# A change to a kernel

A Trainium2 kernel in Tile for eight cores. Each change is traced through the code before it is run; then its result is given, and at the end why.

## The kernel

This version passes the check below.

~~~python
import math
import numpy as np
import concourse.bass as bass
from concourse import mybir
BF = mybir.dt.bfloat16
F32 = mybir.dt.float32
I32 = mybir.dt.int32
AF = mybir.ActivationFunctionType
ALU = mybir.AluOpType
AX = mybir.AxisListType
EPS = 1e-5
D = 128
NH = 8
NE = 8
SAFE_W = 34.0 / math.sqrt(D)
def input_shard_spec():
    return {
        "L0_attn_x": (("core_a", "core_b"), None, None),
        "L0_attn_Wq": (None, "hbm"),
        "L0_attn_Wk": (None, "hbm"),
        "L0_attn_Wv": (None, "hbm"),
        "L0_attn_Wproj": ("hbm", None),
    }
def _slope(h):
    return 2.0 ** (-0.5 * (h + 1))
def _groups(slot):
    if slot < 2:
        return [(j, j + 1, 128 * j + 64) for j in range(4)]
    return [(0, 2, 128), (2, 4, 384)]
def _bias_columns():
    cols = {}
    for h in range(4):
        for i in range(4):
            for (j0, j1, ref) in _groups(h):
                if j1 > i:
                    cols.setdefault((h, 128 * i - ref), len(cols))
    return cols
BCOLS = _bias_columns()
NB = len(BCOLS)
def _tables():
    import ml_dtypes
    p = np.arange(128, dtype=np.float64)
    t = np.zeros((8, 128, NB + 16 + 8), np.float32)
    for r in range(8):
        for (h, delta), c in BCOLS.items():
            t[r, :, c] = _slope(h + 8 * (r % 2)) * (p + delta)
        for i in range(4):
            for h in range(4, 8):
                f = np.exp(_slope(h + 8 * (r % 2)) * (p + 128 * i - 256)).astype(np.float32)
                t[r, :, NB + 4 * i + h - 4] = f.astype(ml_dtypes.bfloat16).astype(np.float32)
        for h in range(8):
            t[r, :, NB + 16 + h] = _slope(h + 8 * (r % 2))
    return t
def _const_matrices():
    c = np.zeros((128, 2, 128), np.float32)
    for R in range(8):
        for q in range(16):
            for j in range(2):
                c[R * 16 + q, j, j * 64 + (R // 2) * 16 + q] = 1.0
    return c
def kernel(tc, ins, outs):
    nc = tc.nc
    import ml_dtypes
    x, Wq, Wk, Wv, Wp = (ins["L0_attn_" + n] for n in ("x", "Wq", "Wk", "Wv", "Wproj"))
    out = outs[0]
    nc.scalar.preload_act_table_set("natural_log_exp_and_others")
    pid = nc.sync.partition_id()
    cmat_d = nc.inline_tensor(_const_matrices().astype(ml_dtypes.bfloat16), name="cmat_d")
    tab_d = nc.inline_tensor(_tables(), name="tab_d")
    groups = [list(range(8))]
    with (
        tc.sbuf_pool(name="const", bufs=1) as cp,
        tc.sbuf_pool(name="wts", bufs=1) as wp,
        tc.sbuf_pool(name="work", bufs=2) as sp,
        tc.sbuf_pool(name="small", bufs=4) as sm,
        tc.psum_pool(name="ps", bufs=2) as ps,
    ):
        cm = cp.tile([128, 2, 128], BF, name="cm")
        xs = cp.tile([128, 4, 512], BF, name="xs")
        wqs = wp.tile([128, 4, 1024], BF, name="wqs")
        wks = wp.tile([128, 4, 1024], BF, name="wks")
        wvs = wp.tile([128, 4, 1024], BF, name="wvs")
        wps = wp.tile([128, 8, 512], BF, name="wps")
        rwb = cp.tile([128, 3, 128], BF, name="rwb")
        tab = cp.tile([128, NB + 24], F32, name="tab")
        xr = x[0].rearrange("(a p) c -> p a c", p=128)
        nc.sync.dma_start(out=xs[:, 0:2], in_=xr[:, 0:2])
        for i, n in enumerate(("q_rms_w", "k_rms_w", "subln_w")):
            nc.gpsimd.dma_start(out=rwb[:, i, :], in_=ins["L0_attn_" + n].rearrange("(o p) -> o p", o=1).broadcast_to([128, 128]))
        def load(t, w, c0, c1):
            nc.sync.dma_start(out=t[:, :, c0:c1], in_=w.rearrange("(a p) c -> p a c", p=128)[:, :, c0:c1])
        load(wqs, Wq, 0, 256)
        load(wks, Wk, 0, 256)
        load(wvs, Wv, 0, 512)
        nc.sync.dma_start(out=tab[:], in_=tab_d[bass.ds(pid, 1)].rearrange("o p c -> (o p) c"))
        load(wqs, Wq, 256, 512)
        load(wks, Wk, 256, 512)
        load(wvs, Wv, 512, 1024)
        nc.sync.dma_start(out=xs[:, 2:4], in_=xr[:, 2:4])
        load(wqs, Wq, 512, 1024)
        load(wks, Wk, 512, 1024)
        nc.sync.dma_start(out=wps[:], in_=Wp.rearrange("(h p) c -> p h c", p=128))
        nc.sync.dma_start(out=cm[:], in_=cmat_d[:])
        wr = cp.tile([128, 4, 8], BF, name="wr")
        nc.sync.dma_start(out=wr[:], in_=ins["L0_ffn_w_router"].rearrange("(a p) e -> p a e", p=128))
        wfc, wpj = [], []
        for e in range(NE):
            f = wp.tile([128, 4, 512], BF, name=f"wfc{e}")
            nc.sync.dma_start(out=f[:], in_=ins["L0_ffn_w_fc"][e].rearrange("(a p) d -> p a d", p=128))
            g = wp.tile([128, 4, 512], BF, name=f"wpj{e}")
            nc.sync.dma_start(out=g[:], in_=ins["L0_ffn_w_proj"][e].rearrange("(a p) d -> p a d", p=128))
            wfc.append(f)
            wpj.append(g)
        msel = (cm[:, 0], cm[:, 1])
        onest = cp.tile([128, 128], BF, name="onest")
        nc.gpsimd.memset(onest[:], 1.0)
        identt = cp.tile([128, 128], BF, name="identt")
        nc.gpsimd.affine_select(out=identt[:], in_=onest[:], pattern=[[1, 128]], compare_op=ALU.is_equal, fill=0.0, base=0, channel_multiplier=-1)
        ident, ones = identt[:], onest[:]
        wab = cp.tile([128, 128], F32, name="wab")
        nc.vector.tensor_mul(wab[:], rwb[:, 0], rwb[:, 1])
        wmx = cp.tile([128, 1], F32, name="wmx")
        nc.vector.tensor_reduce(wmx[:], wab[:], AX.X, ALU.max, apply_absolute_value=True)
        unsafe = cp.tile([1, 1], I32, name="unsafe")
        nc.vector.tensor_scalar(unsafe[:], wmx[0:1, :], SAFE_W, None, ALU.is_gt)
        safe = cp.tile([128, 1], F32, name="safe")
        nc.vector.tensor_scalar(safe[:], wmx[:], SAFE_W, None, ALU.is_le)
        wjunk = cp.tile([128, 128], F32, name="wjunk")
        wqk0 = cp.tile([128, 1], F32, name="wqk0")
        nc.vector.tensor_tensor_reduce(wjunk[:], wab[:], ident, 1.0 / math.sqrt(D), 0.0, ALU.mult, ALU.add, wqk0[:])
        subw0 = cp.tile([128, 1], F32, name="subw0")
        nc.vector.tensor_tensor_reduce(wjunk[:], rwb[:, 2], ident, 1.0, 0.0, ALU.mult, ALU.add, subw0[:])
        wqk = cp.tile([128, 1], F32, name="wqk")
        nc.vector.tensor_mul(wqk[:], wqk0[:], safe[:])
        subw = cp.tile([128, 1], F32, name="subw")
        nc.vector.tensor_mul(subw[:], subw0[:], safe[:])
        iota8 = cp.tile([128, 8], F32, name="iota8")
        nc.gpsimd.iota(iota8[:], pattern=[[1, 8]], base=0, channel_multiplier=0, allow_small_or_imprecise_dtypes=True)
        xT = [cp.tile([128, 4, 256], BF, name=f"xT{p}") for p in range(2)]
        def xtrans(p):
            for cc_ in range(2):
                tp = ps.tile([128, 2, 2, 128], BF, name="tp", tag="S")
                for c in range(2):
                    for o in range(2):
                        nc.tensor.transpose(tp[:, c, o, :], xs[:, 2 * p + o, (2 * cc_ + c) * 128 : (2 * cc_ + c) * 128 + 128], ident)
                (nc.vector.tensor_copy if cc_ else nc.scalar.copy)(xT[p][:, 2 * cc_ : 2 * cc_ + 2, :], tp.rearrange("p c o t -> p c (o t)"))
        vx = cp.tile([128, 4, NH, 129], BF, name="vx")
        nc.gpsimd.memset(vx[:, :, 0:4, 128:129], 1.0)
        vfac = tab[:, NB : NB + 16].rearrange("p (i h) -> p i h", i=4)
        nc.gpsimd.tensor_copy(vx[:, :, 4:8, 128], vfac)
        khT = [cp.tile([128, 2, 512], BF, name=f"kh{u}") for u in range(4)]
        rkk = [cp.tile([128, 2, 4], F32, name=f"rk{u}") for u in range(4)]
        yT = [[cp.tile([128, 2, 256], BF, name=f"yT{p}{u}") for u in range(4)] for p in range(2)]
        everys = [cp.tile([128, 8, 512], BF, name=f"every{pc}") for pc in range(2)]
        st = {}
        def Q(n):
            p, u = divmod(n, 4)
            qp = ps.tile([128, 2, 256], F32, name="qp", tag="q", bufs=1)
            for o in range(2):
                for k in range(4):
                    nc.tensor.matmul(qp[:, o], wqs[:, k, (2 * u + o) * 128 : (2 * u + o) * 128 + 128], xT[p][:, k, :], start=k == 0, stop=k == 3)
            q2 = sp.tile([128, 2, 256], BF, name="q2")
            nc.scalar.activation(q2[:], qp[:], AF.Square)
            st["q", n] = qp, q2
        def K(n):
            p, u = divmod(n, 4)
            ts = slice(256 * p, 256 * p + 256)
            kp = ps.tile([128, 2, 256], F32, name="kp", tag="kv")
            for o in range(2):
                for k in range(4):
                    nc.tensor.matmul(kp[:, o], wks[:, k, (2 * u + o) * 128 : (2 * u + o) * 128 + 128], xT[p][:, k, :], start=k == 0, stop=k == 3)
            kh = khT[u][:, :, ts]
            nc.vector.tensor_copy(kh, kp[:])
            k2 = sp.tile([128, 2, 256], BF, name="k2")
            nc.vector.tensor_mul(k2[:], kh, kh)
            st["k", n] = k2
        def SS(n):
            qp, q2 = st.pop(("q", n))
            ss = ps.tile([128, 2, 256], F32, name="ss", tag="ss", bufs=1)
            nc.tensor.matmul(ss[:], ones, q2[:], start=True, stop=True)
            lq = sp.tile([128, 2, 256], F32, name="lq")
            nc.scalar.activation(lq[:], ss[:], AF.Ln, bias=EPS, scale=1.0 / D)
            rq = sp.tile([128, 2, 256], F32, name="rq")
            nc.scalar.activation(rq[:], lq[:], AF.Exp, scale=-0.5)
            qh = sp.tile([128, 2, 256], BF, name="qh")
            nc.vector.scalar_tensor_tensor(qh[:], qp[:], wqk[:], rq[:], ALU.mult, ALU.mult)
            st["qh", n] = qh
        def KS(n):
            p, u = divmod(n, 4)
            k2 = st.pop(("k", n))
            ks = ps.tile([128, 2, 2], F32, name="ks", tag="ss", bufs=1)
            for o in range(2):
                for i in range(2):
                    nc.tensor.matmul(ks[:, o, i : i + 1], k2[:, o, i * 128 : i * 128 + 128], ones[:, 0:1], start=True, stop=True)
            lk = sm.tile([128, 2, 2], F32, name="lk")
            nc.scalar.activation(lk[:], ks[:], AF.Ln, bias=EPS, scale=1.0 / D)
            nc.scalar.activation(rkk[u][:, :, 2 * p : 2 * p + 2], lk[:], AF.Exp, scale=-0.5)
        def V(p, g, o):
            i = 2 * p + o
            vp = ps.tile([128, 4, 128], F32, name="vp", tag="kv")
            for k in range(4):
                nc.tensor.matmul(vp[:], xT[p][:, k, o * 128 : o * 128 + 128], wvs[:, k, g * 512 : g * 512 + 512], start=k == 0, stop=k == 3)
            if g == 0:
                (nc.vector.tensor_copy if p else nc.scalar.copy)(vx[:, i, 0:4, 0:128], vp[:])
            else:
                nc.vector.tensor_tensor(vx[:, i, 4:8, 0:128], vp[:], vfac[:, i].unsqueeze(2).broadcast_to([128, 4, 128]), ALU.mult)
        def S(n, o, b):
            p, u = divmod(n, 4)
            h, qh = 2 * u + o, st["qh", n]
            sps = ps.tile([128, 2, 256], F32, name="sps", tag="S")
            pt = sp.tile([128, 2, 256], BF, name=f"pt{b}")
            diag = b == p
            for ii in range(2):
                i, f = 2 * b + ii, ii if diag else 0
                nc.tensor.matmul(sps[:, ii, 0 : 256 - 128 * f], khT[u][:, o, i * 128 : i * 128 + 128], qh[:, o, 128 * f : 256], start=True, stop=True)
            for ii in range(2):
                i, f = 2 * b + ii, ii if diag else 0
                w = 256 - 128 * f
                rk = rkk[u][:, o, i : i + 1]
                if h >= 4:
                    nc.scalar.activation(pt[:, ii, 0:w], sps[:, ii, 0:w], AF.Exp, scale=rk)
                else:
                    for (j0, j1, ref) in _groups(h):
                        a, e = max(j0, i, 2 * p), min(j1, 2 * p + 2)
                        if a >= e:
                            continue
                        col = BCOLS[(h, 128 * i - ref)]
                        sl = slice(128 * (a - 2 * p - f), 128 * (e - 2 * p - f))
                        nc.scalar.activation(pt[:, ii, sl], sps[:, ii, sl], AF.Exp, bias=tab[:, col : col + 1], scale=rk)
            if diag:
                nc.gpsimd.affine_select(out=pt[:, :, 0:128], in_=pt[:, :, 0:128], pattern=[[0, 2], [1, 128]], compare_op=ALU.is_ge, fill=0.0, base=0, channel_multiplier=-1)
            st["pt", n, o, b] = pt
        def PV(n, o):
            p, u = divmod(n, 4)
            h = 2 * u + o
            if o == 0:
                st["y1", n] = sp.tile([128, 2, 2, 128], BF, name="y1"), sm.tile([128, 4], F32, name="sq")
            y1, sq = st["y1", n]
            yp = ps.tile([128, 2, 129], F32, name="yp", tag="y", bufs=1)
            for jo in range(2):
                j = 2 * p + jo
                for i in range(j + 1):
                    f = i % 2 if i // 2 == p else 0
                    c0 = 128 * (jo - f)
                    nc.tensor.matmul(yp[:, jo, :], st["pt", n, o, i // 2][:, i % 2, c0 : c0 + 128], vx[:, i, h, :], start=i == 0, stop=i == j)
            rl = sm.tile([128, 2], F32, name="rl")
            nc.vector.reciprocal(rl[:], yp[:, :, 128])
            nc.vector.tensor_tensor(y1[:, o], yp[:, :, 0:128], rl[:].unsqueeze(2).broadcast_to([128, 2, 128]), ALU.mult)
            for jo in range(2):
                junk = sp.tile([128, 128], BF, name="junk")
                c = 2 * o + jo
                nc.vector.tensor_tensor_reduce(junk[:], y1[:, o, jo], y1[:, o, jo], 1.0, 0.0, ALU.mult, ALU.add, sq[:, c : c + 1])
        def N(n):
            y1, sq = st.pop(("y1", n))
            ly = sm.tile([128, 4], F32, name="ly")
            nc.scalar.activation(ly[:], sq[:], AF.Ln, bias=EPS, scale=1.0 / D)
            ry = sm.tile([128, 4], F32, name="ry")
            nc.scalar.activation(ry[:], ly[:], AF.Exp, scale=-0.5)
            yn = sp.tile([128, 4, 128], BF, name="yn")
            nc.gpsimd.tensor_tensor(yn[:], y1.rearrange("p o j d -> p (o j) d"), ry[:].unsqueeze(2).broadcast_to([128, 4, 128]), ALU.mult)
            st["yn", n] = yn
        def T(n):
            p, u = divmod(n, 4)
            yn = st.pop(("yn", n))
            tp = ps.tile([128, 512], BF, name="tp", tag="misc", bufs=1)
            for c in range(4):
                nc.tensor.transpose(tp[:, c * 128 : c * 128 + 128], yn[:, c, :], ident)
            nc.vector.tensor_scalar(yT[p][u].rearrange("p o t -> p (o t)"), tp[:], subw[:], None, ALU.mult)
        parts = [cp.tile([128, 2, 512], BF, name=f"part{pc}") for pc in range(2)]
        recvs = [cp.tile([128, 2, 512], BF, name=f"recv{pc}") for pc in range(2)]
        def PJ(pc, o):
            pp = ps.tile([128, 512], F32, name="pp", tag="kv")
            for h in range(NH):
                nc.tensor.matmul(pp[:], yT[pc][h // 2][:, h % 2, o * 128 : o * 128 + 128], wps[:, h, :], start=h == 0, stop=h == NH - 1)
            nc.vector.scalar_tensor_tensor(parts[pc][:, o, :], xs[:, 2 * pc + o, :], 0.5, pp[:], ALU.mult, ALU.add)
        def exchange(pc, between):
            recv = recvs[pc]
            with tc.collective(replica_groups=groups, shared_outs=[recv[:]], sems=1) as cc:
                inc = cc.remote_dma_broadcast_einops(recv[:], parts[pc][:], remote_sem=cc.sems[0], rearrange="R (S q) a f -> S (R q) a f")
                between()
                cc.wait_inc(cc.sems[0], inc, acquire=[recv[:]])
        x1f, wtok, x1Ts = {}, {}, {}
        def R1(pc):
            recv = recvs[pc]
            xp = ps.tile([128, 512], F32, name="xp", tag="y", bufs=1)
            for j in range(2):
                nc.tensor.matmul(xp[:], msel[j], recv[:, j, :], start=j == 0, stop=j == 1)
            x1 = cp.tile([128, 512], F32, name=f"x1_{pc}")
            x1b = sp.tile([128, 512], BF, name="x1b")
            layernorm(nc, sm, xp, [(nc.vector, x1b[:]), (nc.vector, x1[:])])
            x1f[pc] = x1
            st["x1b", pc] = x1b
        def R2(pc):
            x1b = st.pop(("x1b", pc))
            tp = ps.tile([128, 512], BF, name="tp", tag="misc", bufs=1)
            for c in range(4):
                nc.tensor.transpose(tp[:, c * 128 : c * 128 + 128], x1b[:, c * 128 : c * 128 + 128], ident)
            x1T = cp.tile([128, 4, 128], BF, name=f"x1T{pc}")
            nc.scalar.copy(x1T[:], tp.rearrange("p (c t) -> p c t", c=4))
            x1Ts[pc] = x1T
        def R3(pc):
            x1T = x1Ts[pc]
            lg = ps.tile([128, 8], F32, name="lg", tag="misc", bufs=1)
            for k in range(4):
                nc.tensor.matmul(lg[:], x1T[:, k], wr[:, k, :], start=k == 0, stop=k == 3)
            lgs = sm.tile([128, 8], F32, name="lgs")
            nc.vector.tensor_copy(lgs[:], lg[:])
            mx = sm.tile([128, 8], F32, name="mx")
            ix = sm.tile([128, 8], mybir.dt.uint32, name="ix")
            nc.vector.max_with_indices(mx[:], ix[:], lgs[:])
            ixf = sm.tile([128, 2], F32, name="ixf")
            nc.vector.tensor_copy(ixf[:], ix[:, 0:2])
            ed = sm.tile([128, 1], F32, name="ed")
            nc.vector.tensor_sub(ed[:], mx[:, 1:2], mx[:, 0:1])
            nc.scalar.activation(ed[:], ed[:], AF.Exp)
            p1 = sm.tile([128, 2], F32, name="p1")
            nc.vector.tensor_scalar(p1[:, 1:2], ed[:], 1.0, None, ALU.add)
            nc.vector.reciprocal(p1[:, 0:1], p1[:, 1:2])
            nc.vector.tensor_mul(p1[:, 1:2], p1[:, 0:1], ed[:])
            wa = sm.tile([128, 8], F32, name="wa")
            nc.vector.tensor_scalar(wa[:], iota8[:], ixf[:, 0:1], p1[:, 0:1], ALU.is_equal, ALU.mult)
            wb = sm.tile([128, 8], F32, name="wb")
            nc.vector.tensor_scalar(wb[:], iota8[:], ixf[:, 1:2], p1[:, 1:2], ALU.is_equal, ALU.mult)
            wt = cp.tile([128, 8], F32, name=f"wt{pc}")
            nc.vector.tensor_add(wt[:], wa[:], wb[:])
            wtok[pc] = wt
        def FC(pc, e):
            hp = ps.tile([128, 4, 128], F32, name="hp", tag="S")
            for d in range(4):
                for k in range(4):
                    nc.tensor.matmul(hp[:, d], wfc[e][:, k, d * 128 : d * 128 + 128], x1Ts[pc][:, k, :], start=k == 0, stop=k == 3)
            r = sp.tile([128, 4, 128], BF, name="r")
            nc.scalar.activation(r[:], hp[:], AF.Relu)
            hh = sp.tile([128, 4, 128], BF, name="hh")
            nc.vector.tensor_mul(hh[:], r[:], r[:])
            st["hh", pc, e] = hh
        def EP(pc, e):
            hh = st.pop(("hh", pc, e))
            yp = ps.tile([128, 512], F32, name="ype", tag="kv")
            for k in range(4):
                nc.tensor.matmul(yp[:], hh[:, k], wpj[e][:, k, :], start=k == 0, stop=k == 3)
            nc.vector.scalar_tensor_tensor(x1f[pc][:], yp[:], wtok[pc][:, e : e + 1], x1f[pc][:], ALU.mult, ALU.add)
        def LN2(pc):
            ob = cp.tile([128, 512], BF, name=f"ob{pc}")
            layernorm(nc, sm, x1f[pc], [(nc.vector, ob[:])])
            st["ob", pc] = ob
        def finish(pc, engs):
            ob, every = st["ob", pc], everys[pc]
            with tc.collective(replica_groups=groups, shared_outs=[every[:]], sems=1) as cc:
                inc = cc.remote_dma_broadcast_einops(every[:], ob[:], remote_sem=cc.sems[0], repeat="R p f -> S p R f")
                cc.wait_inc(cc.sems[0], inc, acquire=[every[:]])
            for j in range(2):
                a = 2 * pc + j
                for b in range(4):
                    engs[b % len(engs)].dma_start(
                        out=out[b, a * 128 : a * 128 + 128, :].rearrange("(r q) f -> q r f", q=16),
                        in_=every[j * 64 + b * 16 : j * 64 + b * 16 + 16],
                    )
        def slow_attention():
            slope = tab[:, NB + 16 : NB + 24]
            yS = everys[0]
            with tc.For_i(0, NH, 1) as h:
                hs = bass.ds(h * 128, 128)
                nrm = []
                for w, sc in ((wqs, wqk0[:]), (wks, 1.0)):
                    qp = ps.tile([128, 2, 256], F32, name="qp_s", tag="kv")
                    for p in range(2):
                        for k in range(4):
                            nc.tensor.matmul(qp[:, p], w[:, k, hs], xT[p][:, k, :], start=k == 0, stop=k == 3)
                    q2 = everys[1][:, 3]
                    nc.scalar.activation(q2, qp.rearrange("p a t -> p (a t)"), AF.Square)
                    ss = ps.tile([128, 512], F32, name="ss_s", tag="ss", bufs=1)
                    nc.tensor.matmul(ss[:], ones, q2, start=True, stop=True)
                    rq = sp.tile([128, 512], F32, name="rq_s", bufs=1)
                    nc.scalar.activation(rq[:], ss[:], AF.Ln, bias=EPS, scale=1.0 / D)
                    nc.scalar.activation(rq[:], rq[:], AF.Exp, scale=-0.5)
                    qn = sp.tile([128, 512], BF, name="qn_s")
                    nc.vector.scalar_tensor_tensor(qn[:], qp.rearrange("p a t -> p (a t)"), sc, rq[:], ALU.mult, ALU.mult)
                    nrm.append(qn)
                qn, kn = nrm
                vv = everys[1][:, 0].rearrange("p (i d) -> p i d", i=4)
                vp = ps.tile([128, 4, 128], F32, name="vp_s", tag="kv")
                for i in range(4):
                    for k in range(4):
                        nc.tensor.matmul(vp[:, i], xT[i // 2][:, k, (i % 2) * 128 : (i % 2) * 128 + 128], wvs[:, k, hs], start=k == 0, stop=k == 3)
                nc.vector.tensor_copy(vv, vp[:])
                tpy = ps.tile([128, 512], BF, name="tpy_s", tag="q", bufs=1)
                for j in range(4):
                    n = 128 * j + 128
                    sps = ps.tile([128, 512], F32, name="sps_s", tag="S")
                    nc.tensor.matmul(sps[:, 0:n], qn[:, j * 128 : j * 128 + 128], kn[:, 0:n], start=True, stop=True)
                    dm = sp.tile([128, 512], F32, name="dm_s", bufs=1)
                    nc.gpsimd.iota(dm[:], pattern=[[1, 512]], base=-128 * j, channel_multiplier=-1, allow_small_or_imprecise_dtypes=True)
                    sc = sp.tile([128, 512], F32, name="sc_s", bufs=1)
                    nc.vector.scalar_tensor_tensor(sc[:, 0:n], dm[:, 0:n], slope[:, bass.ds(h, 1)], sps[:, 0:n], ALU.mult, ALU.add)
                    nc.gpsimd.affine_select(out=sc[:, 0:n], in_=sc[:, 0:n], pattern=[[-1, n]], compare_op=ALU.is_ge, fill=-1e30, base=128 * j, channel_multiplier=1)
                    m = sm.tile([128, 1], F32, name="m_s")
                    nc.vector.tensor_reduce(m[:], sc[:, 0:n], AX.X, ALU.max, negate=True)
                    l = sm.tile([128, 1], F32, name="l_s")
                    pr = everys[1][:, 1]
                    nc.scalar.activation(pr[:, 0:n], sc[:, 0:n], AF.Exp, bias=m[:], accum_out=l[:])
                    tp = ps.tile([128, 512], BF, name="tp_s", tag="misc", bufs=1)
                    for i in range(j + 1):
                        nc.tensor.transpose(tp[:, i * 128 : i * 128 + 128], pr[:, i * 128 : i * 128 + 128], ident)
                    pT = everys[1][:, 2]
                    nc.vector.tensor_copy(pT[:, 0:n], tp[:, 0:n])
                    yp = ps.tile([128, 128], F32, name="yp_s", tag="y", bufs=1)
                    for i in range(j + 1):
                        nc.tensor.matmul(yp[:], pT[:, i * 128 : i * 128 + 128], vv[:, i], start=i == 0, stop=i == j)
                    nc.vector.reciprocal(l[:], l[:])
                    y1 = sp.tile([128, 128], F32, name="y1_s", bufs=1)
                    nc.vector.tensor_scalar(y1[:], yp[:], l[:], None, ALU.mult)
                    s2 = sm.tile([128, 1], F32, name="s2_s")
                    yj = sp.tile([128, 128], BF, name="yj_s", bufs=1)
                    nc.scalar.activation(yj[:], y1[:], AF.Square, accum_out=s2[:])
                    nc.scalar.activation(s2[:], s2[:], AF.Ln, bias=EPS, scale=1.0 / D)
                    nc.scalar.activation(s2[:], s2[:], AF.Exp, scale=-0.5)
                    nc.vector.tensor_scalar(yj[:], y1[:], s2[:], None, ALU.mult)
                    nc.tensor.transpose(tpy[:, j * 128 : j * 128 + 128], yj[:], ident)
                nc.vector.tensor_scalar(yS[:, bass.ds(h, 1)].rearrange("p o t -> p (o t)"), tpy[:], subw0[:], None, ALU.mult)
            for a in range(4):
                pp = ps.tile([128, 512], F32, name="pp_s", tag="kv")
                for h in range(NH):
                    nc.tensor.matmul(pp[:], yS[:, h, a * 128 : a * 128 + 128], wps[:, h, :], start=h == 0, stop=h == NH - 1)
                nc.vector.scalar_tensor_tensor(xs[:, a, :], pp[:], 2.0, xs[:, a, :], ALU.mult, ALU.add)
        xtrans(0)
        E = mybir.EngineType
        flag = nc.values_load(unsafe[0:1, 0:1], skip_runtime_bounds_check_because="only compared with 0")
        with tc.If(flag > 0):
            xtrans(1)
            slow_attention()
        fill = {
            0: [lambda: V(0, 1, 0), lambda: xtrans(1)],
            1: [lambda: V(0, 1, 1)],
            2: [lambda: V(1, 0, 0)],
            3: [lambda: V(1, 0, 1)],
            4: [lambda: V(1, 1, 0), lambda: V(1, 1, 1)],
            5: [lambda: PJ(0, 0), lambda: PJ(0, 1)],
            6: [],
            7: [],
        }
        def slot(n):
            p = n // 4
            for b in range(p + 1):
                S(n, 0, b)
            Q(n + 1)
            if n:
                PV(n - 1, 1)
            K(n + 1)
            SS(n + 1)
            if n:
                N(n - 1)
            S(n, 1, 0)
            PV(n, 0)
            for f in fill[n]:
                f()
            if p:
                S(n, 1, 1)
            KS(n + 1)
            if n:
                T(n - 1)
        def last_slot():
            S(7, 0, 0)
            S(7, 0, 1)
            R2(0)
            PV(6, 1)
            R3(0)
            FC(0, 0)
            S(7, 1, 0)
            N(6)
            PV(7, 0)
            S(7, 1, 1)
            FC(0, 1)
            T(6)
            EP(0, 0)
            PV(7, 1)
        with tc.manual_schedule():
            Q(0)
            K(0)
            SS(0)
            V(0, 0, 0)
            KS(0)
            V(0, 0, 1)
            for n in range(6):
                slot(n)
            exchange(0, lambda: slot(6))
            R1(0)
            last_slot()
            N(7)
            FC(0, 2)
            EP(0, 1)
            T(7)
            PJ(1, 0)
            PJ(1, 1)
            def moe0():
                for e in range(3, 6):
                    FC(0, e)
                    EP(0, e - 1)
            exchange(1, moe0)
            R1(1)
            FC(0, 6)
            EP(0, 5)
            R2(1)
            FC(0, 7)
            EP(0, 6)
            R3(1)
            FC(1, 0)
            EP(0, 7)
            LN2(0)
            FC(1, 1)
            EP(1, 0)
            finish(0, [nc.sync])
            for e in range(2, NE):
                FC(1, e)
                EP(1, e - 1)
            EP(1, NE - 1)
            LN2(1)
            finish(1, [nc.sync, nc.scalar])
def layernorm(nc, sm, src, dsts):
    st = sm.tile([128, 6], F32, name="st")
    nc.vector.bn_stats(st[:], src[:])
    mv = sm.tile([128, 2], F32, name="mv")
    nc.vector.bn_aggr(mv[:], st[:])
    lv = sm.tile([128, 1], F32, name="lv")
    nc.scalar.activation(lv[:], mv[:, 1:2], AF.Ln, bias=EPS)
    rv = sm.tile([128, 1], F32, name="rv")
    nc.scalar.activation(rv[:], lv[:], AF.Exp, scale=-0.5)
    for eng, dst in dsts:
        eng.tensor_scalar(dst, src[:], mv[:, 0:1], rv[:], ALU.subtract, ALU.mult)
~~~

## The check

Each version is built for the chip and then run in the instruction-level simulator with its race detector on. The run must end, and the outputs must be finite and agree with the reference within bounds. A version can fail by a data race, a semaphore race, a deadlock, NaN or inf, wrong values, a read of memory that it has not written, or a refusal by the build. The simulator fills memory that was never written with NaN and refuses most reads of bytes that still belong to an earlier tile. Tile gives a tile its slot at its first write; tiles of one tag take their slots in the order in which the code first writes them, while other ready work may be reordered; a deadlock over slots is found when the kernel is built.

## Change 1, to the kernel above

~~~diff
--- before.py
+++ after.py
@@ -56,7 +56,7 @@
     for R in range(8):
         for q in range(16):
             for j in range(2):
-                c[R * 16 + q, j, j * 64 + (R // 2) * 16 + q] = 1.0
+                c[R * 16 + q, j, (R // 2) * 32 + j * 16 + q] = 1.0
     return c
 def kernel(tc, ins, outs):
     nc = tc.nc
@@ -83,10 +83,11 @@
         wps = wp.tile([128, 8, 512], BF, name="wps")
         rwb = cp.tile([128, 3, 128], BF, name="rwb")
         tab = cp.tile([128, NB + 24], F32, name="tab")
-        xr = x[0].rearrange("(a p) c -> p a c", p=128)
-        nc.sync.dma_start(out=xs[:, 0:2], in_=xr[:, 0:2])
+        xr = x[0].rearrange("(a q s) c -> a s q c", q=16, s=8)
+        for a in range(2):
+            nc.sync.dma_start(out=xs[:, a], in_=xr[a])
         for i, n in enumerate(("q_rms_w", "k_rms_w", "subln_w")):
-            nc.gpsimd.dma_start(out=rwb[:, i, :], in_=ins["L0_attn_" + n].rearrange("(o p) -> o p", o=1).broadcast_to([128, 128]))
+            (nc.scalar if i < 2 else nc.gpsimd).dma_start(out=rwb[:, i, :], in_=ins["L0_attn_" + n].rearrange("(o p) -> o p", o=1).broadcast_to([128, 128]))
         def load(t, w, c0, c1):
             nc.sync.dma_start(out=t[:, :, c0:c1], in_=w.rearrange("(a p) c -> p a c", p=128)[:, :, c0:c1])
         load(wqs, Wq, 0, 256)
@@ -96,7 +97,8 @@
         load(wqs, Wq, 256, 512)
         load(wks, Wk, 256, 512)
         load(wvs, Wv, 512, 1024)
-        nc.sync.dma_start(out=xs[:, 2:4], in_=xr[:, 2:4])
+        for a in range(2, 4):
+            nc.sync.dma_start(out=xs[:, a], in_=xr[a])
         load(wqs, Wq, 512, 1024)
         load(wks, Wk, 512, 1024)
         nc.sync.dma_start(out=wps[:], in_=Wp.rearrange("(h p) c -> p h c", p=128))
@@ -128,22 +130,21 @@
         wjunk = cp.tile([128, 128], F32, name="wjunk")
         wqk0 = cp.tile([128, 1], F32, name="wqk0")
         nc.vector.tensor_tensor_reduce(wjunk[:], wab[:], ident, 1.0 / math.sqrt(D), 0.0, ALU.mult, ALU.add, wqk0[:])
-        subw0 = cp.tile([128, 1], F32, name="subw0")
-        nc.vector.tensor_tensor_reduce(wjunk[:], rwb[:, 2], ident, 1.0, 0.0, ALU.mult, ALU.add, subw0[:])
         wqk = cp.tile([128, 1], F32, name="wqk")
         nc.vector.tensor_mul(wqk[:], wqk0[:], safe[:])
-        subw = cp.tile([128, 1], F32, name="subw")
-        nc.vector.tensor_mul(subw[:], subw0[:], safe[:])
         iota8 = cp.tile([128, 8], F32, name="iota8")
         nc.gpsimd.iota(iota8[:], pattern=[[1, 8]], base=0, channel_multiplier=0, allow_small_or_imprecise_dtypes=True)
         xT = [cp.tile([128, 4, 256], BF, name=f"xT{p}") for p in range(2)]
         def xtrans(p):
-            for cc_ in range(2):
-                tp = ps.tile([128, 2, 2, 128], BF, name="tp", tag="S")
-                for c in range(2):
-                    for o in range(2):
-                        nc.tensor.transpose(tp[:, c, o, :], xs[:, 2 * p + o, (2 * cc_ + c) * 128 : (2 * cc_ + c) * 128 + 128], ident)
-                (nc.vector.tensor_copy if cc_ else nc.scalar.copy)(xT[p][:, 2 * cc_ : 2 * cc_ + 2, :], tp.rearrange("p c o t -> p c (o t)"))
+            for o in range(2):
+                tp = ps.tile([128, 4, 128], BF, name="tp", tag="S")
+                for c in range(4):
+                    nc.tensor.transpose(tp[:, c, :], xs[:, 2 * p + o, c * 128 : c * 128 + 128], ident)
+                for c in range(0, 4, 2):
+                    nc.scalar.copy(
+                        xT[p][:, c : c + 2, o * 128 : o * 128 + 128].rearrange("p c (q s) -> p c s q", s=8),
+                        tp[:, c : c + 2].rearrange("p c (s q) -> p c s q", s=8),
+                    )
         vx = cp.tile([128, 4, NH, 129], BF, name="vx")
         nc.gpsimd.memset(vx[:, :, 0:4, 128:129], 1.0)
         vfac = tab[:, NB : NB + 16].rearrange("p (i h) -> p i h", i=4)
@@ -151,7 +152,7 @@
         khT = [cp.tile([128, 2, 512], BF, name=f"kh{u}") for u in range(4)]
         rkk = [cp.tile([128, 2, 4], F32, name=f"rk{u}") for u in range(4)]
         yT = [[cp.tile([128, 2, 256], BF, name=f"yT{p}{u}") for u in range(4)] for p in range(2)]
-        everys = [cp.tile([128, 8, 512], BF, name=f"every{pc}") for pc in range(2)]
+        everys = [cp.tile([128, 8, 512], BF, name=f"ev{pc}") for pc in range(2)]
         st = {}
         def Q(n):
             p, u = divmod(n, 4)
@@ -234,7 +235,7 @@
             p, u = divmod(n, 4)
             h = 2 * u + o
             if o == 0:
-                st["y1", n] = sp.tile([128, 2, 2, 128], BF, name="y1"), sm.tile([128, 4], F32, name="sq")
+                st["y1", n] = sp.tile([128, 2, 2, 128], BF, name="y1", bufs=3), sm.tile([128, 4], F32, name="sq")
             y1, sq = st["y1", n]
             yp = ps.tile([128, 2, 129], F32, name="yp", tag="y", bufs=1)
             for jo in range(2):
@@ -265,7 +266,9 @@
             tp = ps.tile([128, 512], BF, name="tp", tag="misc", bufs=1)
             for c in range(4):
                 nc.tensor.transpose(tp[:, c * 128 : c * 128 + 128], yn[:, c, :], ident)
-            nc.vector.tensor_scalar(yT[p][u].rearrange("p o t -> p (o t)"), tp[:], subw[:], None, ALU.mult)
+            nc.vector.tensor_scalar(
+                yT[p][u].rearrange("p o (j s q) -> p (o j) q s", j=2, s=8),
+                tp.rearrange("p (c q s) -> p c q s", c=4, s=8), subw[:, 1:2], None, ALU.mult)
         parts = [cp.tile([128, 2, 512], BF, name=f"part{pc}") for pc in range(2)]
         recvs = [cp.tile([128, 2, 512], BF, name=f"recv{pc}") for pc in range(2)]
         def PJ(pc, o):
@@ -280,14 +283,18 @@
                 between()
                 cc.wait_inc(cc.sems[0], inc, acquire=[recv[:]])
         x1f, wtok, x1Ts = {}, {}, {}
-        def R1(pc):
+        def R1a(pc):
             recv = recvs[pc]
-            xp = ps.tile([128, 512], F32, name="xp", tag="y", bufs=1)
+            xp = ps.tile([128, 512], F32, name="xp", tag="kv")
             for j in range(2):
                 nc.tensor.matmul(xp[:], msel[j], recv[:, j, :], start=j == 0, stop=j == 1)
+            st["ln1", pc] = xp, LNa(xp, 1)
+        def R1b(pc):
+            xp, (mv, rv) = st.pop(("ln1", pc))
             x1 = cp.tile([128, 512], F32, name=f"x1_{pc}")
             x1b = sp.tile([128, 512], BF, name="x1b")
-            layernorm(nc, sm, xp, [(nc.vector, x1b[:]), (nc.vector, x1[:])])
+            nc.vector.tensor_scalar(x1b[:], xp[:], mv[:, 0:1], rv[:], ALU.subtract, ALU.mult)
+            nc.vector.tensor_scalar(x1[:], xp[:], mv[:, 0:1], rv[:], ALU.subtract, ALU.mult)
             x1f[pc] = x1
             st["x1b", pc] = x1b
         def R2(pc):
@@ -296,9 +303,9 @@
             for c in range(4):
                 nc.tensor.transpose(tp[:, c * 128 : c * 128 + 128], x1b[:, c * 128 : c * 128 + 128], ident)
             x1T = cp.tile([128, 4, 128], BF, name=f"x1T{pc}")
-            nc.scalar.copy(x1T[:], tp.rearrange("p (c t) -> p c t", c=4))
+            nc.vector.tensor_copy(x1T[:], tp.rearrange("p (c t) -> p c t", c=4))
             x1Ts[pc] = x1T
-        def R3(pc):
+        def R3a(pc):
             x1T = x1Ts[pc]
             lg = ps.tile([128, 8], F32, name="lg", tag="misc", bufs=1)
             for k in range(4):
@@ -308,11 +315,14 @@
             mx = sm.tile([128, 8], F32, name="mx")
             ix = sm.tile([128, 8], mybir.dt.uint32, name="ix")
             nc.vector.max_with_indices(mx[:], ix[:], lgs[:])
-            ixf = sm.tile([128, 2], F32, name="ixf")
-            nc.vector.tensor_copy(ixf[:], ix[:, 0:2])
             ed = sm.tile([128, 1], F32, name="ed")
             nc.vector.tensor_sub(ed[:], mx[:, 1:2], mx[:, 0:1])
             nc.scalar.activation(ed[:], ed[:], AF.Exp)
+            ixf = sm.tile([128, 2], F32, name="ixf")
+            nc.vector.tensor_copy(ixf[:], ix[:, 0:2])
+            st["r3", pc] = ed, ixf
+        def R3b(pc):
+            ed, ixf = st.pop(("r3", pc))
             p1 = sm.tile([128, 2], F32, name="p1")
             nc.vector.tensor_scalar(p1[:, 1:2], ed[:], 1.0, None, ALU.add)
             nc.vector.reciprocal(p1[:, 0:1], p1[:, 1:2])
@@ -324,8 +334,19 @@
             wt = cp.tile([128, 8], F32, name=f"wt{pc}")
             nc.vector.tensor_add(wt[:], wa[:], wb[:])
             wtok[pc] = wt
+        def LNa(src, halves):
+            w = 512 // halves
+            stt = sm.tile([128, 2, 6], F32, name="stt")
+            for o in range(halves):
+                nc.vector.bn_stats(stt[:, o], src[:, o * w : o * w + w])
+            mv = sm.tile([128, 2], F32, name="mv")
+            nc.vector.bn_aggr(mv[:], stt[:, 0:halves].rearrange("p o s -> p (o s)"))
+            rv = sm.tile([128, 1], F32, name="rv")
+            nc.scalar.activation(rv[:], mv[:, 1:2], AF.Ln, bias=EPS)
+            nc.scalar.activation(rv[:], rv[:], AF.Exp, scale=-0.5)
+            return mv, rv
         def FC(pc, e):
-            hp = ps.tile([128, 4, 128], F32, name="hp", tag="S")
+            hp = ps.tile([128, 4, 128], F32, name="hp", tag="ss" if e % 2 else "q", bufs=1)
             for d in range(4):
                 for k in range(4):
                     nc.tensor.matmul(hp[:, d], wfc[e][:, k, d * 128 : d * 128 + 128], x1Ts[pc][:, k, :], start=k == 0, stop=k == 3)
@@ -334,31 +355,43 @@
             hh = sp.tile([128, 4, 128], BF, name="hh")
             nc.vector.tensor_mul(hh[:], r[:], r[:])
             st["hh", pc, e] = hh
-        def EP(pc, e):
+        def EP(pc, e, halves=1):
             hh = st.pop(("hh", pc, e))
-            yp = ps.tile([128, 512], F32, name="ype", tag="kv")
-            for k in range(4):
-                nc.tensor.matmul(yp[:], hh[:, k], wpj[e][:, k, :], start=k == 0, stop=k == 3)
-            nc.vector.scalar_tensor_tensor(x1f[pc][:], yp[:], wtok[pc][:, e : e + 1], x1f[pc][:], ALU.mult, ALU.add)
-        def LN2(pc):
+            w = 512 // halves
+            for o in range(halves):
+                cs = slice(o * w, o * w + w)
+                yp = ps.tile([128, w], F32, name="ype", tag="kv")
+                for k in range(4):
+                    nc.tensor.matmul(yp[:], hh[:, k], wpj[e][:, k, cs], start=k == 0, stop=k == 3)
+                nc.vector.scalar_tensor_tensor(x1f[pc][:, cs], yp[:], wtok[pc][:, e : e + 1], x1f[pc][:, cs], ALU.mult, ALU.add)
+        def LN2a(pc, halves):
+            st["ln2", pc] = LNa(x1f[pc], halves)
+        def LN2b(pc):
+            mv, rv = st.pop(("ln2", pc))
             ob = cp.tile([128, 512], BF, name=f"ob{pc}")
-            layernorm(nc, sm, x1f[pc], [(nc.vector, ob[:])])
+            nc.vector.tensor_scalar(ob[:], x1f[pc][:], mv[:, 0:1], rv[:], ALU.subtract, ALU.mult)
             st["ob", pc] = ob
-        def finish(pc, engs):
-            ob, every = st["ob", pc], everys[pc]
-            with tc.collective(replica_groups=groups, shared_outs=[every[:]], sems=1) as cc:
-                inc = cc.remote_dma_broadcast_einops(every[:], ob[:], remote_sem=cc.sems[0], repeat="R p f -> S p R f")
-                cc.wait_inc(cc.sems[0], inc, acquire=[every[:]])
-            for j in range(2):
-                a = 2 * pc + j
-                for b in range(4):
-                    engs[b % len(engs)].dma_start(
-                        out=out[b, a * 128 : a * 128 + 128, :].rearrange("(r q) f -> q r f", q=16),
-                        in_=every[j * 64 + b * 16 : j * 64 + b * 16 + 16],
+        def finish(pc, n, engs):
+            ob, ev = st["ob", pc], everys[pc]
+            w = 128 // n
+            with tc.collective(replica_groups=groups, shared_outs=[ev[:]], sems=n) as cc:
+                incs = []
+                for o in range(n):
+                    p = slice(o * w, o * w + w)
+                    incs.append(cc.remote_dma_broadcast_einops(ev[p], ob[p], remote_sem=cc.sems[o], repeat="R p f -> S p R f"))
+                for o in range(n):
+                    p = slice(o * w, o * w + w)
+                    cc.wait_inc(cc.sems[o], incs[o], acquire=[ev[p]])
+                    engs[o % len(engs)].dma_start(
+                        out=out[4 // n * o : 4 // n * (o + 1), 256 * pc : 256 * pc + 256, :].rearrange("b (aq s) f -> b aq (s f)", s=8),
+                        in_=ev[p].rearrange("p s f -> p (s f)"),
                     )
         def slow_attention():
+            subw0 = sm.tile([128, 1], F32, name="subw0")
+            nc.vector.tensor_tensor_reduce(wjunk[:], rwb[:, 2], ident, 1.0, 0.0, ALU.mult, ALU.add, subw0[:])
             slope = tab[:, NB + 16 : NB + 24]
             yS = everys[0]
+            scr = [everys[1][:, i] for i in range(4)]
             with tc.For_i(0, NH, 1) as h:
                 hs = bass.ds(h * 128, 128)
                 nrm = []
@@ -367,7 +400,7 @@
                     for p in range(2):
                         for k in range(4):
                             nc.tensor.matmul(qp[:, p], w[:, k, hs], xT[p][:, k, :], start=k == 0, stop=k == 3)
-                    q2 = everys[1][:, 3]
+                    q2 = scr[3]
                     nc.scalar.activation(q2, qp.rearrange("p a t -> p (a t)"), AF.Square)
                     ss = ps.tile([128, 512], F32, name="ss_s", tag="ss", bufs=1)
                     nc.tensor.matmul(ss[:], ones, q2, start=True, stop=True)
@@ -378,7 +411,7 @@
                     nc.vector.scalar_tensor_tensor(qn[:], qp.rearrange("p a t -> p (a t)"), sc, rq[:], ALU.mult, ALU.mult)
                     nrm.append(qn)
                 qn, kn = nrm
-                vv = everys[1][:, 0].rearrange("p (i d) -> p i d", i=4)
+                vv = scr[0].rearrange("p (i d) -> p i d", i=4)
                 vp = ps.tile([128, 4, 128], F32, name="vp_s", tag="kv")
                 for i in range(4):
                     for k in range(4):
@@ -397,12 +430,12 @@
                     m = sm.tile([128, 1], F32, name="m_s")
                     nc.vector.tensor_reduce(m[:], sc[:, 0:n], AX.X, ALU.max, negate=True)
                     l = sm.tile([128, 1], F32, name="l_s")
-                    pr = everys[1][:, 1]
+                    pr = scr[1]
                     nc.scalar.activation(pr[:, 0:n], sc[:, 0:n], AF.Exp, bias=m[:], accum_out=l[:])
                     tp = ps.tile([128, 512], BF, name="tp_s", tag="misc", bufs=1)
                     for i in range(j + 1):
                         nc.tensor.transpose(tp[:, i * 128 : i * 128 + 128], pr[:, i * 128 : i * 128 + 128], ident)
-                    pT = everys[1][:, 2]
+                    pT = scr[2]
                     nc.vector.tensor_copy(pT[:, 0:n], tp[:, 0:n])
                     yp = ps.tile([128, 128], F32, name="yp_s", tag="y", bufs=1)
                     for i in range(j + 1):
@@ -417,7 +450,9 @@
                     nc.scalar.activation(s2[:], s2[:], AF.Exp, scale=-0.5)
                     nc.vector.tensor_scalar(yj[:], y1[:], s2[:], None, ALU.mult)
                     nc.tensor.transpose(tpy[:, j * 128 : j * 128 + 128], yj[:], ident)
-                nc.vector.tensor_scalar(yS[:, bass.ds(h, 1)].rearrange("p o t -> p (o t)"), tpy[:], subw0[:], None, ALU.mult)
+                nc.vector.tensor_scalar(
+                    yS[:, bass.ds(h, 1)].rearrange("p o (j s q) -> p (o j) q s", j=4, s=8),
+                    tpy.rearrange("p (c q s) -> p c q s", c=4, s=8), subw0[:], None, ALU.mult)
             for a in range(4):
                 pp = ps.tile([128, 512], F32, name="pp_s", tag="kv")
                 for h in range(NH):
@@ -439,11 +474,17 @@
             6: [],
             7: [],
         }
+        subw = cp.tile([128, 2], F32, name="subw")
+        def out_weight():
+            nc.vector.tensor_tensor_reduce(wjunk[:], rwb[:, 2], ident, 1.0, 0.0, ALU.mult, ALU.add, subw[:, 0:1])
+            nc.vector.tensor_mul(subw[:, 1:2], subw[:, 0:1], safe[:])
         def slot(n):
             p = n // 4
             for b in range(p + 1):
                 S(n, 0, b)
             Q(n + 1)
+            if n > 1:
+                T(n - 2)
             if n:
                 PV(n - 1, 1)
             K(n + 1)
@@ -457,73 +498,69 @@
             if p:
                 S(n, 1, 1)
             KS(n + 1)
-            if n:
-                T(n - 1)
-        def last_slot():
-            S(7, 0, 0)
-            S(7, 0, 1)
-            R2(0)
-            PV(6, 1)
-            R3(0)
-            FC(0, 0)
-            S(7, 1, 0)
-            N(6)
-            PV(7, 0)
-            S(7, 1, 1)
-            FC(0, 1)
-            T(6)
-            EP(0, 0)
-            PV(7, 1)
         with tc.manual_schedule():
             Q(0)
             K(0)
             SS(0)
+            out_weight()
             V(0, 0, 0)
             KS(0)
             V(0, 0, 1)
             for n in range(6):
                 slot(n)
             exchange(0, lambda: slot(6))
-            R1(0)
-            last_slot()
+            S(7, 0, 0)
+            S(7, 0, 1)
+            R1a(0)
+            PV(6, 1)
+            R1b(0)
+            T(5)
+            S(7, 1, 0)
+            R2(0)
+            PV(7, 0)
+            N(6)
+            S(7, 1, 1)
+            FC(0, 0)
+            R3a(0)
+            FC(0, 1)
+            R3b(0)
+            T(6)
+            PV(7, 1)
+            EP(0, 0)
+            FC(0, 2)
             N(7)
-            FC(0, 2)
             EP(0, 1)
+            FC(0, 3)
+            EP(0, 2)
             T(7)
+            FC(0, 4)
             PJ(1, 0)
             PJ(1, 1)
             def moe0():
-                for e in range(3, 6):
-                    FC(0, e)
-                    EP(0, e - 1)
+                EP(0, 3)
+                FC(0, 5)
+                EP(0, 4)
+                FC(0, 6)
             exchange(1, moe0)
-            R1(1)
-            FC(0, 6)
+            R1a(1)
             EP(0, 5)
-            R2(1)
+            R1b(1)
             FC(0, 7)
             EP(0, 6)
-            R3(1)
+            R2(1)
+            EP(0, 7)
             FC(1, 0)
-            EP(0, 7)
-            LN2(0)
+            LN2a(0, 1)
+            R3a(1)
             FC(1, 1)
+            LN2b(0)
+            R3b(1)
             EP(1, 0)
-            finish(0, [nc.sync])
+            finish(0, 1, [nc.sync])
             for e in range(2, NE):
                 FC(1, e)
                 EP(1, e - 1)
-            EP(1, NE - 1)
-            LN2(1)
-            finish(1, [nc.sync, nc.scalar])
-def layernorm(nc, sm, src, dsts):
-    st = sm.tile([128, 6], F32, name="st")
-    nc.vector.bn_stats(st[:], src[:])
-    mv = sm.tile([128, 2], F32, name="mv")
-    nc.vector.bn_aggr(mv[:], st[:])
-    lv = sm.tile([128, 1], F32, name="lv")
-    nc.scalar.activation(lv[:], mv[:, 1:2], AF.Ln, bias=EPS)
-    rv = sm.tile([128, 1], F32, name="rv")
-    nc.scalar.activation(rv[:], lv[:], AF.Exp, scale=-0.5)
-    for eng, dst in dsts:
-        eng.tensor_scalar(dst, src[:], mv[:, 0:1], rv[:], ALU.subtract, ALU.mult)
+            EP(1, NE - 1, 2)
+            LN2a(1, 2)
+            LN2b(1)
+            finish(1, 2, [nc.sync, nc.scalar])
~~~

### Trace

1. The diff, hunk by hunk.
- `_const_matrices`: the column of the one becomes `(R // 2) * 32 + j * 16 + q`.
- `xs` loads: four DMAs from `"(a q s) c -> a s q c"`; two `rwb` rows move to the scalar queue.
- `subw0`/`subw`: `subw0` moves into `slow_attention`; `subw` becomes [128,2], filled by `out_weight()`.
- `xtrans`: one "S" tile per `o`, with permuting ScalarE copies.
- `everys` tiles are renamed; `y1` gets bufs=3.
- `T`: permuted write of `yT`, scalar `subw[:, 1:2]`.
- `R1`, `R3`, `LN2` are split; `xp` moves from "y" to "kv"; the R2 copy moves to VectorE.
- `FC`: tag "S" becomes "ss"/"q". `EP` gets `halves`.
- `finish`: n sems, partition slices, merged output DMAs inside the collective.
- `slow_attention`: `scr` aliases, permuted `yS` write.
- Schedule: `T` lags by two; the tail is reordered.

2. Token order at load. `xr[a]` is [8,16,512], so partition 16s+q of `xs[:, a]` holds token 128a+8q+s. For s=1, q=2: partition 18, token 128a+17. The SBUF side stays [128,512] with dim 0 as its partition, so the Trainium skill's DMA rule against later dims that step partitions is kept. The two sides differ in rank but both count 65536 elements. Whether the DMA builder accepts that is not shown; the output DMA has the same trait. This stays a residual risk.

3. Does `xtrans` restore natural order? The transpose gives `tp[:, c, 16s+q]`. The destination view `"p c (q s) -> p c s q"` at (s,q) is 8q+s, and the source view at (s,q) is 16s+q. Partition 18 therefore goes to column 17, which is token 17. Every column of `xT[p][:, c:c+2, 128o:128o+128]` is written over c=0,2. One partition dim and three free dims are used; PSUM reads in bf16 are legal on ScalarE. Q, K, V and the causal masks see natural order as before.

4. Does PJ add matching rows? `T` reads `"p (c q s) -> p c q s"`, natural, and writes `"p o (j s q) -> p (o j) q s"`. With c=2o+j, token 17 lands at column 128j+18. The strides of o (256) and j (128) merge into one step. PJ's output partition 18 then carries token 17, as does `xs` partition 18. `slow_attention` has the same permutation with j=4 and adds into `xs[:, a]`, so both paths agree.

5. Exchange and selection. `"R (S q) a f -> S (R q) a f"` gives core S the rows 16S..16S+15, that is s=S, at partitions 16R+q. The new `cm` sums both R of batch b=R//2 into row 32b+16j+q. Check: R=5, j=1, q=3 gives row 64+16+3=83. Its token is 256pc+128+24+S, that is 256pc+8·19+S, with aq=19=83-64. In `finish`, `ev[83, S]` goes to out[2, 256pc+8·19+S] through `"b (aq s) f -> b aq (s f)"`. Values agree, and all 128 rows get two ones per j from distinct R.

6. Halved finish. For n=2, w=64: o=0 sends rows 0..63 under `sems[0]` and writes batches 0..1; o=1 sends rows 64..127 under `sems[1]` and writes batches 2..3. Could the first output DMA read bytes still arriving? It reads `ev[0:64]` after `wait_inc(cc.sems[0], ..., acquire=[ev[p]])`, and `sems[1]` guards the disjoint half. Each semaphore has one kind of increment and one wait, so no other increment can meet it. Other instructions already sit inside a collective through `between()`. Each `everys` tile has one exchange only, so no later remote write meets the output read.

7. `subw`. `out_weight()` is traced after SS(0), before the first `T` at slot 2. It writes column 0, then column 1 from column 0 and `safe`. `T` reads column 1. In the slow branch `subw0` is written before the loop that reads it. `wjunk` is reused on one engine with tracked dependencies. No unwritten read.

8. `rwb` on the scalar queue. The skill says a cast during DMA needs GpSimd. Is the source bf16? The dtype of `q_rms_w` is not printed. `x`, the projections and the router weights all go through `nc.sync` into BF tiles in the passing kernel, which would be casts were they float32. The norm weights probably share that dtype, but `setup_float32` leaves some doubt.

9. PSUM. S2 + q1 + kv2 + ss1 + y1 + misc1 = 8 banks, unchanged; `hp` is 2 KiB, one bank. FC(0,0) takes "q" after qp(7), last read by SS(7). FC(0,1) takes "ss" after ks(7), read by its Ln. `xp` holds a kv slot from R1a(1) to R1b(1) with EP(0,5) between: that takes the other slot, whose earlier holder EP(0,4) is drained by a VectorE op queued earlier. No cycle. For pc=0 no kv tile lies between R1a and R1b.

10. Order of tails. T(3) runs in slot 5 before PJ(0,0) in `fill[5]`; T(4) in slot 6; T(5), T(6), T(7) explicitly, all before PJ(1,0). `yn` has two buffers: N(n-1) follows T(n-2), so at most two live. `y1(7)` needs y1(4), released by N(4) in slot 5. `pt0` for S(7,1,0) needs PV(6,1), which precedes it. S(7,1,1) likewise. N(6) follows PV(6,1), N(7) follows PV(7,1).

11. MoE. FC/EP for pc=0: FC0, FC1, EP0, FC2, EP1, FC3, EP2, FC4, EP3, FC5, EP4, FC6, EP5, FC7, EP6, EP7. At most two `hh` live, matching bufs=2. For pc=1 the same holds: FC0, FC1, EP0, the loop, then EP7. `wtok[0]` is set by R3b(0) before EP(0,0), `wtok[1]` by R3b(1) before EP(1,0), and `x1Ts[1]` by R2(1) before FC(1,0). LN2a(0) follows EP(0,7).

12. Could ACT, PE and DVE wait in a ring around R1a(0)? ACT does the S(7,0,*) Exps, then LNa after bn_stats, then S(7,1,0). PE does xp, PV(6,1), T(5), S(7,1,0), R2. DVE does bn_stats, PV(6,1), R1b, T(5), R2's copy. Every wait points earlier in the listing; Pool's N(6) precedes the mask of S(7,1,1). Closed.

13. `LNa` statistics. With halves=1 only `stt[:, 0]` is written, and only `stt[:, 0:halves]` is read. With halves=2 two equal 256-element groups give [128,12] to `bn_aggr`; equal counts combine correctly whether or not counts are weighted. Acceptance of the 12-wide form is a builder matter. `rv` in place is elementwise.

14. Space in bytes per partition: wts 98304; const about 68896 (NB=16, `tab` 160); work 39168 with `y1` at 3072; small about 1312 raw, under 3000 with 32-byte padding. The total is about 207700 raw and near 209200 padded, against about 212,800. Growth is about 1.1 KB. It fits unless unseen constants take over 3 KB.

15. Forecast. No certain fault was found. The riskiest new access is the mid-collective read of `ev[0:64]` while the other half arrives, closed by `wait_inc(cc.sems[o], incs[o], acquire=[ev[p]])`. The remaining doubts include builder refusals: unequal-rank DMA operands, the norm weights' dtype on the scalar queue, and the partial-partition broadcast. A pass is expected.

Verdict before the run: it passes the check (chance of passing: 78 in 100).

### Result

The version passed the check.

## Why change 1 passed

A near version deadlocked:

~~~text
concourse.bass_interp.DeadlockException: Deadlock detected!
Tile yp_1291 (needed by I-1292, InstMatmult from kernel.py::241) is waiting for a slot of tag 'y' of pool 'ps' (bufs=1); all of that tag's slots are held by xp_1281.
If the tiles on a line above must be live at the same time, raise bufs= for their tag or give some of them another tag.
Core 0, ins I-1293, InstMatmult from kernel.py::241 deadlocked waiting for instruction I-1292, InstMatmult from kernel.py::241 to start in instruction I-1293
Core 0, ins I-1294, InstMatmult from kernel.py::241 deadlocked waiting for instruction I-1293, InstMatmult from kernel.py::241 to start in instruction I-1294
[cut]
~~~

From that version to this one (the hunks that bear on the fault; 10 others are left out):

~~~diff
--- before.py
+++ after.py
@@ -279,5 +286,5 @@
         def R1a(pc):
             recv = recvs[pc]
-            xp = ps.tile([128, 512], F32, name="xp", tag="y", bufs=1)
+            xp = ps.tile([128, 512], F32, name="xp", tag="kv")
             for j in range(2):
                 nc.tensor.matmul(xp[:], msel[j], recv[:, j, :], start=j == 0, stop=j == 1)
~~~

The fragile place is the split of `R1`. The schedule reads `R1a(0)`, `PV(6, 1)`, `R1b(0)`: `xp` is written in `R1a` and last read in `R1b`, by the two `tensor_scalar` lines that fill `x1b` and `x1`. `PV(6, 1)`, between them, takes `yp` with `tag="y", bufs=1`.

The near version has the same split of `R1`, as its `R1a` shows, but puts `xp` on `tag="y", bufs=1`. Its message says that `yp_1291` waits for a slot of 'y' and that `xp_1281` holds them all. By that message the slot is freed only by reads that come after the `PV` that wants it; the near version's schedule itself is not printed. The build found the cycle, so there was no program to run.

The line that prevents it is `xp = ps.tile([128, 512], F32, name="xp", tag="kv")`. "kv" has two slots. No kv tile is taken between `R1a(0)` and `R1b(0)`. Between `R1a(1)` and `R1b(1)` only `EP(0, 5)` takes one; `xp` takes the slot that `EP(0, 3)` used, `EP(0, 5)` the slot that `EP(0, 4)` used, and both were drained earlier.

The original kernel also put `xp` on "y", but its `R1` ran `layernorm` at once, before `last_slot` asked for `yp`.

The rule, that tiles of one tag share `bufs` slots, comes from the code's tags and the message.

The trace in hindsight. Step 9 decided it: it followed `xp` through "kv" for both values of `pc`, and step 12 closed the engine order around `R1a(0)`. One clause is false: step 5 ends with "all 128 rows get two ones per j". By `(R // 2) * 32 + j * 16 + q`, each j reaches only 64 rows, and each row gets its two ones from one j alone, from R = 2b and 2b+1. That is the selection the kernel needs, so the verdict does not change. The space sums, recounted, agree: 98304 for weights, 39168 for work, 1312 raw for small, about 207700 in all.

Step 15 named the read of `ev[0:64]` as the riskiest access; the near run shows that the slot held by `xp` was the place where a close version broke.

Steps 2, 8, 13 and 14 left builder doubts: DMA sides of unequal rank, the dtype of the norm weights on the scalar queue, the 12-wide `bn_aggr`, and unseen constants. Step 15 added the partial-partition broadcast. The pass settles them for this build and simulator only; a chip is not run.

To carry over. When a function that writes and reads a PSUM tile is split and other work is scheduled between the halves, check every tile taken in that gap against the split tile's tag and its `bufs`.
